# Graph layer: layer norm, ReLU, normalised neighbour sum, two linear maps, residual

A Trainium2 kernel in raw Bass, and a series of changes to it. Each change is traced through the code, then its result is given.

The kernel normalises node rows, applies ReLU, scales them by a degree factor and stores them in an internal `table`. GpSimd gathers table rows edge by edge in chunks of 128; on the quick path the first `EC` chunks are gathered from `x` instead and normalised afterwards. The tensor engine multiplies each chunk by a one-hot window built on Vector, and Vector adds the PSUM sums into `AG` and `SR`. Behind this walk each 128-node tile is finished: the sync engine loads `h_st` and `x_st`, the tensor engine transposes into `TURN`, the scalar engine copies to `hT` and stages the sums, and Vector combines `SELF`, `FIN` and the input rows into `o_st`. Counting semaphores order every hand-over, and a branch on `quick` selects a general path when edges fall outside their windows.

## The inputs

The reference program's inputs, by name, type and shape:

~~~text
x: float32 [12500, 128]
src: int32 [200000]
dst: int32 [200000]
L0_gnn_W: float32 [128, 256]
L0_gnn_b: float32 [128]
~~~

## The kernel

This version passes the check below. Parts that the changes do not touch are left out, as marked.

~~~python
import concourse.bass as bass
from concourse import mybir
from contextlib import ExitStack
def gnn_layer(nc, x, src, dst, W, b, out):
    f32, bf16, i32 = mybir.dt.float32, mybir.dt.bfloat16, mybir.dt.int32
    ALU = mybir.AluOpType
    ACT = mybir.ActivationFunctionType
    AX = mybir.AxisListType
    N, D = x.shape
    E = src.shape[0]
    P = 128
    TILES = -(-N // P)
    LAST_ROWS = N - (TILES - 1) * P
    SPC = 16
    STEP_E = SPC * P
    STEPS = -(-E // STEP_E)
    CH = STEPS * SPC
    REAL_CH = -(-E // P)
    LAST_CH = REAL_CH - (STEPS - 1) * SPC
    FULL_ROWS = E // STEP_E
    LIST_LOADS = 48 if FULL_ROWS >= 16 else 32
    TAIL_E = E - FULL_ROWS * STEP_E
    NPC = N * P // E
    GC = 8
    GROUPS = CH // GC
    WIN = P
    BACK = (WIN - NPC) // 2
    GW = WIN + NPC * (GC - 1)
    PAD = P // 2
    COLS = TILES * P + 2 * PAD
    ROW = D + 4
    EPS = 1e-5
    FAR = -32768.0
    BATCHES = 7
    PASSES = 7
    CUTS = [0] + [TILES // PASSES * (i + 1) - 1 for i in range(PASSES - 1)] + [TILES]
    ORDER = [6, 5, 0, 1, 2, 3, 4]
    EARLY = [6, 5]
    STAT_GROUPS = [(CUTS[5], CUTS[7]), (CUTS[0], CUTS[2]), (CUTS[2], CUTS[4]), (CUTS[4], CUTS[5])]
    DB, DA = 16, 12
    CB = 4
    PC = CH // PASSES
    PW = (PC // GC - 1) * 4 + DA
    HOT_PASSES = [(0, 2), (2, 4), (4, 6), (6, 7)]
    HPC = 2 * PC
    Q = COLS // DB
    ES = 6 if STEPS > 40 else 1
    EC, EG = ES * SPC, ES * SPC // GC
    ET = -(-((EG - 1) * NPC * GC - BACK + GW) // P)
    LATE = ES + EG + 2
    assert ET == ES + 1 and LATE + ET < STEPS - 1
    BOUNDS = [ES, ES + 1, ES + 2, ES + 3] + ([ES + EG - 1, ES + EG] if ES > 1 else []) + [ES + EG + 1, LATE, LATE + ET, STEPS - 1, STEPS]
    BOUNDS = sorted(set(BOUNDS))
    TQ = P // DB
# ... lines 55 to 58 left out
    table = nc.dram_tensor("table", (TILES * P, ROW), f32, kind="Internal").ap()
    ctx = ExitStack()
    with ctx:
        sb = lambda name, shape, dt: ctx.enter_context(nc.sbuf_tensor(name, shape, dt))
        sem = lambda name: ctx.enter_context(nc.semaphore(name))
        banks = [ctx.enter_context(nc.psum_tensor(f"bank{i}", [P, 512], f32)) for i in range(8)]
        AG = sb("AG", [P, max(COLS, TILES * ROW)], f32)
        SR = sb("SR", [P, COLS], f32)
        EX = sb("EX", [P, EC * ROW], f32)
        xrows = AG[:, 0:TILES * ROW].rearrange("p (t r) -> p t r", r=ROW)
        xall, H = xrows[:, :, 0:D], xrows
        ER = EX[:, :].rearrange("p (j r) -> p j r", r=ROW)
        SP_ROW = 96
        GO = sb("GO", [P, SPC * (ROW + WIN)], f32)
        raw0 = EC * ROW - 3 * STEP_E
        FREE = raw0 // ROW
# ... lines 75 to 100 left out
        edge_of_window = sb("edge_of_window", [P, 1], f32)
        outside = sb("outside", [P, 3], f32)
        flag = sb("flag", [1, 2], f32)
        flag_i = sb("flag_i", [1, 1], i32)
        place_i = sb("place_i", [P, 1], i32)
        place = sb("place", [P, 1], f32)
        lane_b = sb("lane_b", [64, 1], i32)
        diag = sb("diag", [64, CB], f32)
        pick = sb("pick", [64, 2 * P - DB], f32)
        step_node = sb("step_node", [P, STEPS], f32)
        chunk_node = sb("chunk_node", [P, SPC], f32)
        row_i = sb("row_i", [64, 1], i32)
        counting = sb("counting", [P, Q + PW * (CB + 1)], f32)
        cnt = counting[0:64, 0:Q]
        part = counting[0:64, Q:Q + PW]
        own = counting[0:64, Q + PW:Q + PW * (CB + 1)].rearrange("p (q c) -> p q c", c=CB)
        deg_sb = sb("deg_sb", [P, P], f32)
        deg = sb("deg", [P, TILES], f32)
        root = sb("root", [P, TILES], f32)
        norm = sb("norm", [P, TILES], f32)
        idx = sb("idx", [P, SPC], i32)
        G = GO[:, 0:SPC * ROW].rearrange("p (j r) -> p j r", r=ROW)
        OH = GO[:, SPC * ROW:SPC * (ROW + WIN)].rearrange("p (j n) -> p j n", n=WIN)
        waste = GO[:, 0:CH // 2].bitcast(bf16)
        h_st = sb("h_st", [P, ROW], f32)
        x_st = sb("x_st", [P, D], f32)
        a_st = sb("a_st", [P, P], f32)
        s_st = sb("s_st", [1, P], f32)
        hT = sb("hT", [P, P], f32)
        t1 = sb("t1", [P, D], f32)
        o_st = sb("o_st", [P, D], f32)
        grel = sb("grel", [P, GC], f32)
        early_raw, early_f = a_st[0:EC, :].bitcast(i32), hT[0:EC, :]
        early_idx = sb("early_idx", [P, EC], i32)
        tile_i = x_st[:, 0:EC].bitcast(i32)
        tile_f = deg_sb[:, 0:EC]
        wide = first[:, 0:GC * P]
        at_place = wide.bitcast(f32)
        early_oh = counting[:, 0:GC * WIN].rearrange("p (j n) -> p j n", n=WIN)
        found = stats[:, :, :].rearrange("p t k -> p (t k)")[:, 0:GC // 2 * TILES].rearrange("p (j t) -> p j t", t=TILES)
        e_stats = sb("e_stats", [P, GC, 6], f32)
        e_mean2, e_dif, e_var, e_std, e_rstd, e_norm, e_scl, e_off = (
# ... lines 143 to 233 left out
        sums_clear = sem("sums_clear")
        idx_ready = sem("idx_ready")
        waited = sem("waited")
        landed = [sem(f"landed{i}") for i in range(SPC)]
        hot = sem("hot")
        chunk_used = sem("chunk_used")
        group_added = sem("group_added")
        h_loaded = sem("h_loaded")
        x_loaded = sem("x_loaded")
        h_turned = sem("h_turned")
        hT_ready = sem("hT_ready")
        staged = sem("staged")
        fin_mm = sem("fin_mm")
        t1_done = sem("t1_done")
        out_ready = sem("out_ready")
        stored = sem("stored")
        SUM_A, SUM_B, SUM_E, LOOK, TURN, SELF, FIN, NODES = banks
        agg_ps = [SUM_A, SUM_B, SUM_E]
        s_ps = [bank[:, 256:512] for bank in agg_ps]
        def wait_prior(eng, what, value):
            if not (isinstance(value, int) and value == 0):
                eng.wait_ge(what, value)
        def walk(eng, step):
            for a, b in zip(BOUNDS, BOUNDS[1:]):
                if b - a == 1:
                    step(a, a)
                else:
                    with eng.Fori(a, b) as i:
                        step(i, a)
        look_group = lambda i, a: i - ES if a < ES + EG else None
        sum_group = lambda i, a: i - ES - 1 if ES < a <= ES + EG else None
        add_group = lambda i, a: i - ES - 2 if ES + 2 <= a < LATE else None
        done_tile = lambda i, a: i - 2 if a - 2 >= ET else None
        late_tile = lambda i, a: i - LATE if LATE <= a < LATE + ET else None
        def order(i, a):
            if a < LATE:
                return i - 2 - ET
            return LATE - 2 - ET + 2 * (i - LATE) if a < LATE + ET else i - 2
        def next_order(i, a):
            return order(i, a) + (2 if late_tile(i, a) is not None else 1)
        def rows_of(t):
            return LAST_ROWS if isinstance(t, int) and t == TILES - 1 else P
        def flag_value(eng):
            eng.wait_ge(flag_ready, 1)
            return eng.value_load(flag_i[0:1, 0:1], min_val=0, max_val=1)
        block = ctx.enter_context(nc.Block())
        @block.sync
        def _(sp):
            def load_list(raw, lst, list_in, pads):
                k = FULL_ROWS // 16 * 16
                if k:
                    sp.dma_start(raw[0:k, :], lst[0:k * STEP_E].rearrange("(s e) -> s e", e=STEP_E)).then_inc(list_in, 16)
                sp.wait_ge(edge_pads, pads)
                sp.dma_start(raw[k:FULL_ROWS, :], lst[k * STEP_E:FULL_ROWS * STEP_E].rearrange("(s e) -> s e", e=STEP_E)).then_inc(list_in, 16)
                sp.dma_start(raw[FULL_ROWS:STEPS, 0:TAIL_E], lst[FULL_ROWS * STEP_E:E].rearrange("(s e) -> s e", s=1)).then_inc(list_in, 16)
            sp.dma_start(early_raw, src[0:EC * P].rearrange("(c e) -> c e", e=P)).then_inc(early_in, 16)
            load_list(dst_raw, dst, dst_in, 1)
            for i in ORDER:
                t0, t1 = CUTS[i], min(CUTS[i + 1], TILES - 1)
                sp.dma_start(xall[:, t0:t1, :], row_of(x, t0, t1 - t0)).then_inc(x_in[i], 16)
                if t1 == TILES - 1:
                    sp.wait_ge(consts, 2)
                    sp.dma_start(xall[0:LAST_ROWS, TILES - 1, :], x[(TILES - 1) * P:N, :]).then_inc(x_in[i], 16)
                if i == 6:
                    load_list(src_raw, src, src_in, 2)
            sp.dma_start(w_in[:, :], W).then_inc(w_loaded, 16)
            sp.dma_start(brow[0:1, 0:D], b.rearrange("(a d) -> a d", a=1)).then_inc(w_loaded, 16)
            for i, rows, n in ((0, act_rows, 1), (1, act_rows, 2), (2, act_rows, 3), (3, act_rows, 4),
# ... lines 302 to 306 left out
            with sp.If(quick == 0):
                sp.dma_start(xall[:, 0:TILES - 1, :], row_of(x, 0, TILES - 1)).then_inc(x_again, 16)
                sp.dma_start(xall[0:LAST_ROWS, TILES - 1, :], x[(TILES - 1) * P:N, :]).then_inc(x_again, 16)
                sp.wait_ge(all_rows, 1)
                sp.dma_start(row_of(table, 0, TILES), H).then_inc(table_again, 16)
                sp.wait_ge(table_again, 16)
            def load_rows(t, n):
                r = rows_of(t)
                wait_prior(sp, h_turned, n)
                sp.dma_start(h_st[0:r, :], table[bass.ds(t * P, r), :]).then_inc(h_loaded, 16)
                wait_prior(sp, t1_done, n)
                sp.dma_start(x_st[0:r, :], x[bass.ds(t * P, r), :]).then_inc(x_loaded, 16)
            def store_rows(t, n):
                r = rows_of(t)
                sp.wait_ge(out_ready, n + 1)
                sp.dma_start(out[bass.ds(t * P, r), :], o_st[0:r, :]).then_inc(stored, 16)
            def step(i, a):
                t, late = done_tile(i, a), late_tile(i, a)
                if t is None:
                    return
                n = order(i, a)
                if late is not None:
                    load_rows(late, n + 1)
                    store_rows(t, n)
                    load_rows(i - 1, n + 2)
                    store_rows(late, n + 1)
                else:
                    load_rows(i - 1, n + 1)
                    store_rows(t, n)
# ... lines 336 to 341 left out
            with sp.Else():
                load_rows(0, 0)
                with sp.Fori(0, TILES - 2) as t:
                    load_rows(t + 1, t + 1)
                    store_rows(t, t)
                load_rows(TILES - 1, TILES - 1)
                store_rows(TILES - 2, TILES - 2)
                store_rows(TILES - 1, TILES - 1)
            sp.wait_ge(stored, 16 * TILES)
        @block.gpsimd
        def _(pool):
            pool.memset(ident[:, :], 0.0).then_inc(pool_step, 1)
            pool.wait_ge(pool_step, 1)
            pool.affine_select(out=ident[:, :], in_=ident[:, :], compare_op=ALU.not_equal, fill=1.0, base=0,
                               pattern=[[-1, P]], channel_multiplier=1).then_inc(consts, 1)
            pool.memset(xall[:, TILES - 1, :], 0.0).then_inc(consts, 1)
            pool.iota(a_first_i[:, :], pattern=[[-NPC * GC // DB, 2]], base=PAD // DB,
                      channel_multiplier=-2 * NPC * GC // DB).then_inc(consts, 1)
            pool.iota(nodes_i[:, :], pattern=[[1, WIN]], base=0, channel_multiplier=0).then_inc(consts, 1)
            pool.iota(place_i[:, :], pattern=[[0, 1]], base=0, channel_multiplier=1).then_inc(consts, 1)
            pool.memset(brow[0:1, D:D + 1], 1.0).then_inc(consts, 1)
            pool.wait_ge(early_ready, 1)
            for c in range(EC):
                if c == FREE:
                    pool.wait_ge(src_turned, 4)
                    pool.wait_ge(digits_turned, 4)
                    pool.sem_inc(waited)
                pool.indirect_dma_start(ER[:, c, 0:D], None, x[:, :],
                                        bass.IndirectOffsetOnAxis(ap=early_idx[:, c:c + 1], axis=0)).then_inc(early_landed, 16)
            quick = flag_value(pool)
            pool.wait_ge(table_done, 16 * BATCHES)
            def gather(j):
                pool.indirect_dma_start(G[:, j, :], None, table[:, :],
                                        bass.IndirectOffsetOnAxis(ap=idx[:, j:j + 1], axis=0)).then_inc(landed[j], 16)
            with pool.If(quick == 1):
                def step(i, a):
                    for j in range(LAST_CH if a == STEPS - 1 else SPC):
                        if j % GC == 0:
                            pool.wait_ge(idx_ready, 2 * (i - ES) + j // GC + 1)
                            pool.sem_inc(waited)
                        if a > ES and j % 4 == 0:
                            pool.wait_ge(chunk_used, (i - ES - 1) * SPC + j + 4)
                            pool.sem_inc(waited)
                        gather(j)
                walk(pool, step)
            with pool.Else():
                pool.wait_ge(table_again, 16)
                pool.wait_ge(all_rows, 1)
                pool.memset(AG[:, :], 0.0).then_inc(sums_clear, 1)
                pool.wait_ge(sums_clear, 1)
                pool.memset(SR[SP_ROW:SP_ROW + 1, :], 0.0).then_inc(sums_clear, 1)
                with pool.Fori(0, GROUPS) as g:
                    pool.wait_ge(idx_ready, g + 1)
                    pool.wait_ge(all_summed, g * TILES + 1)
                    pool.sem_inc(waited)
                    for j in range(GC):
                        gather(j)
        @block.scalar
        def _(act):
# ... lines 401 to 416 left out
            act.wait_ge(dst_in, LIST_LOADS)
            nc.scalar.copy(dst_f, dst_raw).then_inc(dst_float, 1)
            act.wait_ge(src_in, LIST_LOADS)
            nc.scalar.copy(src_f, src_raw).then_inc(src_float, 1)
            def deviations(g):
                s = slice(*STAT_GROUPS[g])
                act.wait_ge(var_ready, g + 1)
                nc.scalar.activation(std[:, s], var[:, s], ACT.Sqrt).then_inc(std_ready, 1)
            def roots(i, n):
                s = slice(CUTS[i], CUTS[i + n])
                act.wait_ge(deg_ready, i + n)
                nc.scalar.activation(root[:, s], deg[:, s], ACT.Sqrt).then_inc(root_ready, 1)
            def normalize(i, scale, offset, ready):
                for t in range(CUTS[i], CUTS[i + 1]):
                    last = nc.scalar.activation(H[:, t, 0:D], xall[:, t, :], ACT.Relu,
                                                scale=scale[:, t:t + 1], bias=offset[:, t:t + 1])
                last.then_inc(ready, 1)
# ... lines 434 to 459 left out
            normalize(3, scl, off, act_rows)
            act.wait_ge(w_turned, 1)
            nc.scalar.copy(wT[:, :], banks[6][:, 0:2 * D]).then_inc(w_ready, 1)
            roots(4, 2)
# ... lines 464 to 468 left out
            def hand_idx(i, half):
                nc.scalar.copy(idx[:, half * GC:(half + 1) * GC],
                               srci[:, bass.ds(i * SPC + half * GC, GC)]).then_inc(idx_ready, 1)
            def turned_h(t, n):
                r = rows_of(t)
                act.wait_ge(h_turned, n + 1)
                nc.scalar.copy(hT[:, 0:r], TURN[:, 0:r]).then_inc(hT_ready, 1)
            def stage(t, n, adds, added=group_added):
                act.wait_ge(added, adds)
                wait_prior(act, fin_mm, n)
                nc.scalar.copy(a_st[:, :], AG[:, bass.ds(t * P + PAD, P)])
                nc.scalar.copy(s_st[:, :], SR[SP_ROW:SP_ROW + 1, bass.ds(t * P + PAD, P)]).then_inc(staged, 1)
            with act.If(quick == 1):
                def load_wide(e):
                    act.dma_start(wide, src[bass.ds(e * GC * P, GC * P)].rearrange("(o e) -> o e", o=1)
                                  .broadcast_to([P, GC * P])).then_inc(wide_in, 16)
                def early_rows(e):
                    act.wait_ge(e_scl_ready, e + 1)
                    wait_prior(act, e_used, GC * e)
                    nc.scalar.copy(ER[:, 0:GC, D:D + 1].rearrange("p j o -> p (j o)"), e_norm[:, :])
                    for j in range(GC):
                        last = nc.scalar.activation(ER[:, j, 0:D], ER[:, bass.ds(GC * e + j, 1), 0:D].rearrange("p o d -> p (o d)"),
                                                    ACT.Relu, scale=e_scl[:, j:j + 1], bias=e_off[:, j:j + 1])
                    last.then_inc(e_rows, 1)
                def step(i, a):
                    e, late, ahead = look_group(i, a), late_tile(i, a), a < STEPS - 1
                    if done_tile(i, a) is not None:
                        turned_h(i - 2, order(i, a))
                    if late is not None:
                        turned_h(late, order(i, a) + 1)
                        stage(late, order(i, a) + 1, EG, e_added)
                    if sum_group(i, a) is not None:
                        early_rows(sum_group(i, a))
                    if ahead:
                        act.wait_ge(chunk_used, (i - ES) * SPC + GC)
                        hand_idx(i + 1, 0)
                    if e is not None:
                        act.wait_ge(e_var_ready, e + 1)
                        nc.scalar.activation(e_std[:, :], e_var[:, :], ACT.Sqrt).then_inc(e_std_ready, 1)
                    if a - 1 >= ET:
                        stage(i - 1, next_order(i, a), 2 * i + 1 - EG)
                    if ahead:
                        act.wait_ge(chunk_used, (i - ES + 1) * SPC)
                        hand_idx(i + 1, 1)
                    if a + 1 < ES + EG and e is not None:
                        act.wait_ge(looked_up, 2 * (e + 1))
                        load_wide(e + 1)
                load_wide(0)
                hand_idx(ES, 0)
                hand_idx(ES, 1)
                walk(act, step)
                turned_h(TILES - 2, TILES - 2)
                stage(TILES - 1, TILES - 1, GROUPS - EG)
                turned_h(TILES - 1, TILES - 1)
            with act.Else():
                act.wait_ge(all_norm, 1)
                nc.scalar.activation(root[:, :], deg[:, :], ACT.Sqrt).then_inc(all_norm, 1)
                act.wait_ge(all_scaled, 1)
                act.wait_ge(table_done, 16 * BATCHES)
                act.wait_ge(x_again, 32)
                with act.Fori(0, TILES) as t:
                    nc.scalar.activation(H[:, bass.ds(t, 1), 0:D].rearrange("p o d -> p (o d)"),
                                         xall[:, bass.ds(t, 1), :].rearrange("p o d -> p (o d)"), ACT.Relu,
                                         scale=scl[:, bass.ds(t, 1)], bias=off[:, bass.ds(t, 1)]).then_inc(tile_again, 1)
                act.wait_ge(tile_again, TILES)
                act.sem_inc(all_rows)
                with act.Fori(0, GROUPS) as g:
                    act.wait_ge(all_summed, g * TILES + 1)
                    nc.scalar.copy(idx[:, 0:GC], srci[:, bass.ds(g * GC, GC)]).then_inc(idx_ready, 1)
                stage(0, 0, GROUPS * TILES + 1, all_added)
                turned_h(0, 0)
# ... lines 540 to 543 left out
                turned_h(TILES - 1, TILES - 1)
        @block.vector
        def _(dve):
            count = [0]
            def link(ins):
                count[0] += 1
                ins.then_inc(dve_step, 1)
                dve.wait_ge(dve_step, count[0])
            V = nc.vector
            tail = slice(FULL_ROWS // 32 * 32, STEPS)
            V.memset(dst_raw[tail, TAIL_E:STEP_E], N - 1).then_inc(edge_pads, 1)
            V.memset(src_raw[tail, TAIL_E:STEP_E], 0).then_inc(edge_pads, 1)
            dve.wait_ge(early_in, 16)
            V.tensor_copy(early_f, early_raw).then_inc(early_float, 1)
            V.memset(cnt[:, :], 0.0)
            dve.wait_ge(consts, 4)
            V.memset(edge_of_window[:, :], -(WIN - 1.0))
            V.tensor_copy(ident_b[:, :], ident[:, :])
            V.tensor_copy(nodes[:, :], nodes_i[:, :])
            V.tensor_copy(a_first[:, :], a_first_i[:, :]).then_inc(consts_float, 1)
            dve.wait_ge(dst_in, LIST_LOADS)
            V.tensor_single_scalar(b_i, dst_raw, DB - 1, ALU.bitwise_and).then_inc(b_split, 1)
            V.tensor_single_scalar(a_i, dst_raw, 4, ALU.logical_shift_right).then_inc(a_split, 1)
            def statistics(i):
                dve.wait_ge(x_in[i], 16 if i < BATCHES - 1 else 32)
                for t in range(CUTS[i], CUTS[i + 1]):
                    last = V.bn_stats(stats[:, t, :], xall[:, t, :])
                return last
            def variances(i):
                s = slice(*STAT_GROUPS[i])
                V.tensor_tensor(mean2[:, s], stats[:, s, 1], stats[:, s, 4], ALU.add)
                V.tensor_tensor(dif[:, s], stats[:, s, 1], stats[:, s, 4], ALU.subtract)
                link(V.tensor_tensor(var[:, s], stats[:, s, 2], stats[:, s, 5], ALU.add))
                V.tensor_scalar(var[:, s], var[:, s], 1.0 / D, EPS, ALU.mult, ALU.add)
                link(V.scalar_tensor_tensor(out=dif[:, s], in0=dif[:, s], scalar=0.25, in1=dif[:, s],
                                            op0=ALU.mult, op1=ALU.mult))
                V.tensor_tensor(var[:, s], var[:, s], dif[:, s], ALU.add).then_inc(var_ready, 1)
            def scales(i):
                s = slice(*STAT_GROUPS[i])
                dve.wait_ge(std_ready, i + 1)
                link(V.reciprocal(rstd[:, s], std[:, s]))
                V.scalar_tensor_tensor(out=nmr[:, s], in0=mean2[:, s], scalar=-0.5, in1=rstd[:, s],
                                       op0=ALU.mult, op1=ALU.mult).then_inc(ln_ready, 1)
            def hot_digits(n):
                p0, p1 = HOT_PASSES[n]
# ... lines 589 to 597 left out
            def cut_pass(i):
# ... lines 599 to 603 left out
                if i:
                    dve.wait_ge(cnt_added, i)
                V.tensor_tensor(cnt[:, q0:q0 + PW], cnt[:, q0:q0 + PW], part[:, :], ALU.add).then_inc(cnt_added, 1)
            def degrees(i):
                dve.wait_ge(deg_turned, i + 1)
                s = slice(CUTS[i], CUTS[i + 1])
                V.tensor_single_scalar(deg[:, s], banks[7][:, s], 1.0, ALU.max).then_inc(deg_ready, 1)
# ... lines 611 to 616 left out
                    V.tensor_tensor(off[:, s], nmr[:, s], norm[:, s], ALU.mult)
                V.tensor_copy(H[:, s, D:ROW], norm[:, s].unsqueeze(2).broadcast_to([P, CUTS[i + n] - CUTS[i], ROW - D])
                              ).then_inc(scale_ready, 1)
            def scale_rows(i, n):
                s = slice(CUTS[i], CUTS[i + 1])
                dve.wait_ge(pre_ready, n)
                V.tensor_tensor(H[:, s, 0:D], H[:, s, 0:D], norm[:, s].unsqueeze(2).broadcast_to([P, CUTS[i + 1] - CUTS[i], D]),
                                ALU.mult).then_inc(dve_rows, 1)
            link(statistics(6))
            dve.wait_ge(consts, 6)
            V.tensor_single_scalar(row_i[:, :], place_i[0:64, :], 2, ALU.logical_shift_right)
            link(V.tensor_single_scalar(lane_b[:, :], place_i[0:64, :], CB - 1, ALU.bitwise_and))
            V.tensor_tensor(diag[:, :], lane_b[:, :].broadcast_to([64, CB]), nodes_i[0:64, 0:CB], ALU.is_equal)
            V.tensor_copy(place[:, :], place_i[:, :])
            dve.wait_ge(early_ready, 1)
            V.tensor_single_scalar(tile_i[:, :], early_idx[:, :], 7, ALU.logical_shift_right).then_inc(early_tiles, 1)
            dve.wait_ge(early_tiles, 1)
            V.tensor_copy(tile_f[:, :], tile_i[:, :])
            V.memset(pick[:, :], 0.0)
            V.tensor_scalar(step_node[:, :], nodes[:, 0:STEPS], float(NPC * SPC), -float(BACK), ALU.mult, ALU.add)
            link(V.tensor_single_scalar(chunk_node[:, :], nodes[:, 0:SPC], float(NPC), ALU.mult))
            V.tensor_tensor(pick[:, P - DB:P], row_i[:, :].broadcast_to([64, DB]), nodes_i[0:64, 0:DB], ALU.is_equal)
            link(V.tensor_tensor(first[:, :].rearrange("p (s j) -> p s j", j=SPC),
                                 step_node[:, :].unsqueeze(2).broadcast_to([P, STEPS, SPC]),
                                 chunk_node[:, :].unsqueeze(1).broadcast_to([P, STEPS, SPC]), ALU.add))
            rel_v = rel[:, :].rearrange("p (s j) -> p j s", j=SPC)
            first_v = first[:, :].rearrange("p (s j) -> p j s", j=SPC)
            for k in range(4):
                dve.wait_ge(dst_turned, k + 1)
                last = V.tensor_tensor(rel_v[:, 4 * k:4 * k + 4, :],
                                       banks[4 + k][:, 0:4 * STEPS].rearrange("p (j s) -> p j s", j=4),
                                       first_v[:, 4 * k:4 * k + 4, :], ALU.subtract)
            last.then_inc(rel_ready, 1)
            link(statistics(5))
# ... lines 651 to 680 left out
            V.memset(rel[P // 2:P, REAL_CH - 1:REAL_CH], FAR)
            V.memset(rel[:, REAL_CH:CH], FAR).then_inc(outside_summed, 1)
            scales(3)
            cut_pass(4)
# ... lines 685 to 700 left out
            with dve.If(quick == 0):
                dve.sem_inc(own_general)
                V.tensor_tensor(n_i, rel[:, :], first[:, :], ALU.add).then_inc(own_general, 1)
                dve.wait_ge(own_general, 2)
                V.tensor_single_scalar(lo_i, n_i, P - 1, ALU.bitwise_and)
# ... lines 706 to 720 left out
                dve.wait_ge(all_norm, 2)
                V.reciprocal(norm[:, :], root[:, :]).then_inc(all_norm, 1)
                dve.wait_ge(all_norm, 3)
                dve.wait_ge(table_done, 16 * BATCHES)
                V.tensor_tensor(scl[:, :], rstd[:, :], norm[:, :], ALU.mult)
                V.tensor_tensor(off[:, :], nmr[:, :], norm[:, :], ALU.mult)
                V.tensor_copy(H[:, :, D:ROW], norm[:, :].unsqueeze(2).broadcast_to([P, TILES, ROW - D])).then_inc(all_scaled, 1)
            V.tensor_copy(NODES[:, 0:WIN], nodes[:, :]).then_inc(bank_nodes, 1)
            dve.wait_ge(bank_nodes, 1)
            def finish(t, n):
                r = rows_of(t)
                dve.wait_ge(fin_mm, n + 1)
                dve.wait_ge(x_loaded, 16 * (n + 1))
                V.scalar_tensor_tensor(out=t1[0:r, :], in0=SELF[0:r, 0:D], scalar=FIN[0:r, D:D + 1], in1=x_st[0:r, :],
                                       op0=ALU.mult, op1=ALU.add).then_inc(t1_done, 1)
                dve.wait_ge(t1_done, n + 1)
                wait_prior(dve, stored, 16 * n)
                V.scalar_tensor_tensor(out=o_st[0:r, :], in0=FIN[0:r, 0:D], scalar=norm[0:r, bass.ds(t, 1)],
                                       in1=t1[0:r, :], op0=ALU.mult, op1=ALU.add).then_inc(out_ready, 1)
            with dve.If(quick == 1):
                clear = EG * NPC * GC + PAD - BACK + GW - NPC * GC
                dve.wait_ge(table_done, 16 * BATCHES)
                V.memset(AG[:, 0:clear], 0.0)
                V.memset(SR[SP_ROW:SP_ROW + 1, 0:clear], 0.0).then_inc(sums_clear, 1)
                dve.wait_ge(sums_clear, 1)
                def hots(i, half, k, prior):
                    for j in range(half * GC, half * GC + k):
                        if prior and j % 4 == 0:
                            dve.wait_ge(chunk_used, (i - ES - 1) * SPC + j + 4)
                        V.tensor_scalar(OH[:, j, :], NODES[:, 0:WIN], rel[:, bass.ds(i * SPC + j, 1)], None,
                                        ALU.is_equal).then_inc(hot, 1)
                def add(g, half, k=GC, prior=True):
                    w = WIN + NPC * (k - 1)
                    at = g * (NPC * GC) + PAD - BACK
# ... lines 755 to 764 left out
                LINKS = 7
                def mine(ins, e, c):
                    ins.then_inc(early_step, 1)
                    dve.wait_ge(early_step, e * LINKS + c)
                def early_places(e):
                    dve.wait_ge(wide_in, 16 * (e + 1))
                    mine(V.tensor_single_scalar(wide, wide, P - 1, ALU.bitwise_and), e, 1)
                    V.tensor_scalar(at_place, wide, place[:, 0:1], None, ALU.is_equal).then_inc(place_ready, 1)
                def early_variances(e):
                    for j in range(GC):
# ... lines 775 to 780 left out
                    mine(V.scalar_tensor_tensor(out=e_dif[:, :], in0=e_dif[:, :], scalar=0.25, in1=e_dif[:, :],
                                                op0=ALU.mult, op1=ALU.mult), e, 4)
                    V.tensor_tensor(e_var[:, :], e_var[:, :], e_dif[:, :], ALU.add).then_inc(e_var_ready, 1)
                def early_norms(e, half):
                    dve.wait_ge(looked_up, 2 * e + half + 1)
# ... lines 786 to 795 left out
                def early_scales(e):
                    dve.wait_ge(e_std_ready, e + 1)
                    mine(V.reciprocal(e_rstd[:, :], e_std[:, :]), e, 7)
                    V.tensor_tensor(e_scl[:, :], e_rstd[:, :], e_norm[:, :], ALU.mult).then_inc(e_scaled, 1)
                    dve.wait_ge(e_scaled, e + 1)
                    V.scalar_tensor_tensor(out=e_off[:, :], in0=e_mean2[:, :], scalar=-0.5, in1=e_scl[:, :],
                                           op0=ALU.mult, op1=ALU.mult).then_inc(e_scl_ready, 1)
                def early_hots(e):
                    wait_prior(dve, e_used, GC * e)
                    V.tensor_tensor(early_oh[:, :, :], NODES[:, 0:WIN].unsqueeze(1).broadcast_to([P, GC, WIN]),
                                    rel[:, bass.ds(GC * e, GC)].unsqueeze(2).broadcast_to([P, GC, WIN]),
                                    ALU.is_equal).then_inc(e_hot, 1)
                def early_add(e):
                    at = e * (NPC * GC) + PAD - BACK
                    dve.wait_ge(e_used, GC * (e + 1))
                    dve.wait_ge(group_added, 2)
                    wait_prior(dve, e_added, e)
                    V.tensor_tensor(AG[:, bass.ds(at, GW)], AG[:, bass.ds(at, GW)], SUM_E[:, 0:GW], ALU.add)
                    V.tensor_tensor(SR[SP_ROW:SP_ROW + 1, bass.ds(at, GW)], SR[SP_ROW:SP_ROW + 1, bass.ds(at, GW)],
                                    s_ps[2][SP_ROW:SP_ROW + 1, 0:GW], ALU.add).then_inc(e_added, 1)
                def step(i, a):
                    k, prior = LAST_CH if a == STEPS - 1 else SPC, a > ES
                    e, late = look_group(i, a), late_tile(i, a)
                    hots(i, 0, min(k, GC), prior)
                    if prior:
                        add(2 * i - 1, 1, GC, True)
                    if add_group(i, a) is not None:
                        early_add(add_group(i, a))
                    if sum_group(i, a) is not None:
                        early_hots(sum_group(i, a))
                    if e is not None:
                        early_places(e)
                        if a == ES:
                            dve.wait_ge(early_landed, 16 * EC)
                        early_variances(e)
                    hots(i, 1, k - GC, prior)
                    if done_tile(i, a) is not None:
                        finish(i - 2, order(i, a))
                    if e is not None:
                        early_norms(e, 0)
                    if late is not None:
                        finish(late, order(i, a) + 1)
                    add(2 * i, 0, GC, prior)
                    if e is not None:
                        early_norms(e, 1)
                        early_scales(e)
# ... lines 842 to 845 left out
            with dve.Else():
# ... lines 847 to 849 left out
                with dve.Fori(0, GROUPS) as g:
                    dve.wait_ge(all_hot, g * TILES + 1)
                    dve.wait_ge(grel_ready, g * (TILES + 1) + 1)
                    V.tensor_tensor(grel[:, :], rel[:, bass.ds(g * GC, GC)], first[:, bass.ds(g * GC, GC)],
                                    ALU.add).then_inc(grel_ready, 1)
                    with dve.Fori(0, TILES) as w:
                        visit = g * TILES + w
# ... lines 857 to 861 left out
                        dve.wait_ge(all_hot, visit + 2)
                        V.tensor_single_scalar(grel[:, :], grel[:, :], -float(P), ALU.add).then_inc(grel_ready, 1)
                        dve.wait_ge(all_summed, visit + 2)
                        dve.wait_ge(all_added, visit + 1)
# ... lines 866 to 874 left out
        def _(pe):
            T = nc.tensor
# ... lines 877 to 937 left out
            for k in range(2):
                last = T.transpose(banks[6][:, k * D:(k + 1) * D], w_in[:, k * D:(k + 1) * D], ident[:, :])
            last.then_inc(w_turned, 1)
            count_passes(3)
            turn_counts(6)
            quick = flag_value(pe)
            with pe.If(quick == 0):
                pe.sem_inc(all_counted)
                def count_group(g, start):
                    pe.wait_ge(all_hot_ready, g + 1)
                    for j in range(GC):
                        last = T.matmul(banks[4][:, 0:P], hot_hi[:, j, :], hot_lo[:, j, :],
                                        start=start and j == 0, stop=False, skip_group_check=True)
                    last.then_inc(all_counted, 1)
# ... lines 952 to 955 left out
                T.transpose(banks[7][:, 0:TILES], deg_sb[0:TILES, :], ident[0:TILES, 0:TILES]).then_inc(deg_turned, 1)
            def turn_tile(t, n):
                r = rows_of(t)
                pe.wait_ge(h_loaded, 16 * (n + 1))
                T.transpose(TURN[:, 0:r], h_st[0:r, 0:D], ident[0:r, 0:r]).then_inc(h_turned, 1)
            def finish_tile(t, n):
                r = rows_of(t)
                pe.wait_ge(hT_ready, n + 1)
                pe.wait_ge(staged, n + 1)
                wait_prior(pe, out_ready, n)
                T.matmul(SELF[0:r, 0:D], hT[:, 0:r], wT[:, 0:D], start=True, stop=True)
                T.matmul(FIN[0:r, 0:D + 1], s_st[0:1, 0:r], brow[0:1, :], start=True, stop=False, skip_group_check=True)
                T.matmul(FIN[0:r, 0:D], a_st[:, 0:r], wT[:, D:2 * D], start=False, stop=True,
                         skip_group_check=True).then_inc(fin_mm, 1)
            def sum_chunk(agg, s_out, j, start, stop, rows=G, onehot=OH):
                T.matmul(agg, rows[:, j, 0:D], onehot[:, j, :], start=start, stop=stop, skip_group_check=True)
                return T.matmul(s_out, rows[:, j, D - SP_ROW:D + 1], onehot[:, j, :], start=False, stop=stop, skip_group_check=True)
            pe.wait_ge(w_ready, 1)
            with pe.If(quick == 1):
                def look_up(e, half):
                    pe.wait_ge(place_ready, e + 1)
                    wait_prior(pe, picked, 2 * e + half)
                    for j in range(GC // 2):
                        c = half * (GC // 2) + j
                        last = T.matmul(LOOK[:, j * TILES:(j + 1) * TILES], at_place[:, c * P:(c + 1) * P], norm[:, :],
                                        start=(j == 0), stop=(j == GC // 2 - 1), skip_group_check=True)
                    last.then_inc(looked_up, 1)
                def early_sum(e, jj):
                    if jj == 0:
                        pe.wait_ge(e_rows, e + 1)
                        pe.wait_ge(e_hot, e + 1)
                        wait_prior(pe, e_added, e)
                    c0 = NPC * jj
                    sum_chunk(SUM_E[:, c0:c0 + WIN], s_ps[2][0:SP_ROW + 1, c0:c0 + WIN], jj, jj == 0, jj == GC - 1,
                              ER, early_oh).then_inc(e_used, 1)
                def step(i, a):
                    k = LAST_CH if a == STEPS - 1 else SPC
                    late, n = late_tile(i, a), order(i, a)
                    for j in range(k):
                        half, jj = j // GC, j % GC
                        if jj == 0 and a > ES:
                            pe.wait_ge(group_added, 2 * (i - ES) - 1 + half)
                        pe.wait_ge(landed[j], 16 * (i - ES + 1))
                        pe.wait_ge(hot, (i - ES) * SPC + j + 1)
                        c0 = NPC * jj
                        stop = jj == GC - 1 or j == k - 1
                        last = sum_chunk(agg_ps[half][:, c0:c0 + WIN],
                                         s_ps[half][0:SP_ROW + 1, c0:c0 + WIN], j, jj == 0, stop)
                        last.then_inc(chunk_used, 1)
                        if j == 0 and done_tile(i, a) is not None:
                            turn_tile(i - 2, n)
                        if j == 3 and done_tile(i, a) is not None:
                            finish_tile(i - 2, n)
                        if late is not None and j == 4:
                            turn_tile(late, n + 1)
                        if late is not None and j == 6:
                            finish_tile(late, n + 1)
                        if look_group(i, a) is not None and j in (5, 11):
                            look_up(look_group(i, a), j // GC)
                        if sum_group(i, a) is not None and j >= GC:
                            early_sum(sum_group(i, a), jj)
                walk(pe, step)
                for t in (TILES - 2, TILES - 1):
                    turn_tile(t, t)
                    finish_tile(t, t)
            with pe.Else():
                pe.sem_inc(all_summed)
                with pe.Fori(0, GROUPS) as g:
                    for j in range(GC):
                        pe.wait_ge(landed[j], 16 * (g + 1))
                    pe.sem_inc(waited)
                    with pe.Fori(0, TILES) as w:
                        visit = g * TILES + w
                        pe.wait_ge(all_added, visit + 1)
# ... lines 1030 to 1040 left out
def kernel(x, src, dst, L0_gnn_W, L0_gnn_b):
# ... lines 1042 to 1046 left out
    for name, a in (("x", x), ("src", src), ("dst", dst), ("W", L0_gnn_W), ("b", L0_gnn_b)):
        a = np.ascontiguousarray(a)
        arrays[f"in_{name}"] = a
        args.append(nc.dram_tensor(f"in_{name}", a.shape, mybir.dt.from_np(a.dtype), kind="ExternalInput").ap())
    out = nc.dram_tensor("out_nodes", args[0].shape, mybir.dt.float32, kind="ExternalOutput").ap()
# ... lines 1052 to 1055 left out
~~~

## The check

Each version is built for the chip and then run in the instruction-level simulator with its race detector on. The run must end, and the outputs must be finite and agree with the reference within bounds. A version can fail by a data race (a PSUM bank conflict among them), a semaphore race, a deadlock, NaN or inf, wrong values, a read of memory that it has not written, or a refusal by the build. The simulator fills memory that was never written with NaN and refuses most reads of bytes that still belong to an earlier tile.

## Change 1, to the kernel above

~~~diff
--- before.py
+++ after.py
@@ -130,6 +130,7 @@
         t1 = sb("t1", [P, D], f32)
         o_st = sb("o_st", [P, D], f32)
         grel = sb("grel", [P, GC], f32)
+        x_last, o_last = w_in[:, 0:D], w_in[:, D:2 * D]
         early_raw, early_f = a_st[0:EC, :].bitcast(i32), hT[0:EC, :]
         early_idx = sb("early_idx", [P, EC], i32)
         tile_i = x_st[:, 0:EC].bitcast(i32)
@@ -240,6 +241,7 @@
         group_added = sem("group_added")
         h_loaded = sem("h_loaded")
         x_loaded = sem("x_loaded")
+        x_last_in = sem("x_last_in")
         h_turned = sem("h_turned")
         hT_ready = sem("hT_ready")
         staged = sem("staged")
@@ -271,8 +273,9 @@
             return LATE - 2 - ET + 2 * (i - LATE) if a < LATE + ET else i - 2
         def next_order(i, a):
             return order(i, a) + (2 if late_tile(i, a) is not None else 1)
+        is_last = lambda t: isinstance(t, int) and t == TILES - 1
         def rows_of(t):
-            return LAST_ROWS if isinstance(t, int) and t == TILES - 1 else P
+            return LAST_ROWS if is_last(t) else P
         def flag_value(eng):
             eng.wait_ge(flag_ready, 1)
             return eng.value_load(flag_i[0:1, 0:1], min_val=0, max_val=1)
@@ -314,12 +317,16 @@
                 r = rows_of(t)
                 wait_prior(sp, h_turned, n)
                 sp.dma_start(h_st[0:r, :], table[bass.ds(t * P, r), :]).then_inc(h_loaded, 16)
-                wait_prior(sp, t1_done, n)
-                sp.dma_start(x_st[0:r, :], x[bass.ds(t * P, r), :]).then_inc(x_loaded, 16)
+                if is_last(t):
+                    sp.wait_ge(w_turned, 1)
+                else:
+                    wait_prior(sp, t1_done, n)
+                sp.dma_start((x_last if is_last(t) else x_st)[0:r, :], x[bass.ds(t * P, r), :]).then_inc(
+                    x_last_in if is_last(t) else x_loaded, 16)
             def store_rows(t, n):
                 r = rows_of(t)
                 sp.wait_ge(out_ready, n + 1)
-                sp.dma_start(out[bass.ds(t * P, r), :], o_st[0:r, :]).then_inc(stored, 16)
+                sp.dma_start(out[bass.ds(t * P, r), :], (o_last if is_last(t) else o_st)[0:r, :]).then_inc(stored, 16)
             def step(i, a):
                 t, late = done_tile(i, a), late_tile(i, a)
                 if t is None:
@@ -505,6 +512,8 @@
                     if e is not None:
                         act.wait_ge(e_var_ready, e + 1)
                         nc.scalar.activation(e_std[:, :], e_var[:, :], ACT.Sqrt).then_inc(e_std_ready, 1)
+                    if a == STEPS - 1:
+                        turned_h(TILES - 2, TILES - 2)
                     if a - 1 >= ET:
                         stage(i - 1, next_order(i, a), 2 * i + 1 - EG)
                     if ahead:
@@ -517,9 +526,8 @@
                 hand_idx(ES, 0)
                 hand_idx(ES, 1)
                 walk(act, step)
-                turned_h(TILES - 2, TILES - 2)
+                turned_h(TILES - 1, TILES - 1)
                 stage(TILES - 1, TILES - 1, GROUPS - EG)
-                turned_h(TILES - 1, TILES - 1)
             with act.Else():
                 act.wait_ge(all_norm, 1)
                 nc.scalar.activation(root[:, :], deg[:, :], ACT.Sqrt).then_inc(all_norm, 1)
@@ -729,13 +737,18 @@
             dve.wait_ge(bank_nodes, 1)
             def finish(t, n):
                 r = rows_of(t)
+                x_t, o_t = (x_last, o_last) if is_last(t) else (x_st, o_st)
                 dve.wait_ge(fin_mm, n + 1)
-                dve.wait_ge(x_loaded, 16 * (n + 1))
-                V.scalar_tensor_tensor(out=t1[0:r, :], in0=SELF[0:r, 0:D], scalar=FIN[0:r, D:D + 1], in1=x_st[0:r, :],
+                if is_last(t):
+                    dve.wait_ge(x_last_in, 16)
+                else:
+                    dve.wait_ge(x_loaded, 16 * (n + 1))
+                V.scalar_tensor_tensor(out=t1[0:r, :], in0=SELF[0:r, 0:D], scalar=FIN[0:r, D:D + 1], in1=x_t[0:r, :],
                                        op0=ALU.mult, op1=ALU.add).then_inc(t1_done, 1)
                 dve.wait_ge(t1_done, n + 1)
-                wait_prior(dve, stored, 16 * n)
-                V.scalar_tensor_tensor(out=o_st[0:r, :], in0=FIN[0:r, 0:D], scalar=norm[0:r, bass.ds(t, 1)],
+                if not is_last(t):
+                    wait_prior(dve, stored, 16 * n)
+                V.scalar_tensor_tensor(out=o_t[0:r, :], in0=FIN[0:r, 0:D], scalar=norm[0:r, bass.ds(t, 1)],
                                        in1=t1[0:r, :], op0=ALU.mult, op1=ALU.add).then_inc(out_ready, 1)
             with dve.If(quick == 1):
                 clear = EG * NPC * GC + PAD - BACK + GW - NPC * GC
~~~

The last tile's input and output rows get their own buffers inside `w_in`, and the scalar engine's last `turned_h` and `stage` calls are reordered. Two things are to be checked: whether each reordered `turned_h` can finish without depending on a later `stage` and overwrites `hT` only after its last read, and whether all reads of `w_in` precede writes to `x_last` and `o_last`.

In the last step `turned_h(TILES - 2, TILES - 2)` precedes `stage(i - 1, ...)` and waits for `h_turned` at TILES - 1. The tensor engine raises that after its walk. Before it stands `finish_tile` of TILES - 3, which needs `staged` at TILES - 2, raised one step earlier. `h_turned` at TILES follows `finish_tile(TILES - 2, ...)`, whose `staged` at TILES - 1 comes from the last step's stage. Neither copy needs a later stage. The preceding tile's `SELF` matmul, the last reader of `hT`, is issued before the transpose awaited. MATMULs complete in program order, as the Trainium skill's page "TensorE: Matmul & The Clock Gate" states, so that read is over.

`w_in` is read by two transposes, the second raising `w_turned`. The sync engine waits for it before loading `x_last`. Vector writes `o_last` after `fin_mm` at TILES and `x_last_in` at 16, both behind the transposes. `x_loaded` loses only the last tile's 16, and the other tiles ask for no more than 16 * (TILES - 1). The store of `o_last` waits for `out_ready` at TILES.

Verdict: it passes the check.

Result: the version passed the check.

## Change 2, on top of change 1

~~~diff
--- before.py
+++ after.py
@@ -1023,14 +1023,16 @@
                             turn_tile(late, n + 1)
                         if late is not None and j == 6:
                             finish_tile(late, n + 1)
+                        if a == STEPS - 1 and j == k - 2:
+                            turn_tile(TILES - 2, TILES - 2)
                         if look_group(i, a) is not None and j in (5, 11):
                             look_up(look_group(i, a), j // GC)
                         if sum_group(i, a) is not None and j >= GC:
                             early_sum(sum_group(i, a), jj)
                 walk(pe, step)
-                for t in (TILES - 2, TILES - 1):
-                    turn_tile(t, t)
-                    finish_tile(t, t)
+                finish_tile(TILES - 2, TILES - 2)
+                turn_tile(TILES - 1, TILES - 1)
+                finish_tile(TILES - 1, TILES - 1)
             with pe.Else():
                 pe.sem_inc(all_summed)
                 with pe.Fori(0, GROUPS) as g:
~~~

The tensor engine's `turn_tile` for tile `TILES - 2` moves from after the walk into the last step, at chunk `k - 2`. Two things are to be checked: whether `h_loaded` can reach `16 * (TILES - 1)` without needing anything the tensor engine issues after that wait, and whether `TURN` and `hT` are overwritten only after the preceding tile's contents have been consumed.

In the last step i is STEPS - 1. The walk ends with tile i - 2, and the code after it takes TILES - 2 and TILES - 1, so i - 2 is TILES - 3. The last `stage` awaits GROUPS - EG sums, so the last group has chunks, k exceeds GC = 8 and k - 2 is at least 7. `h_loaded` reaches 16 * (TILES - 1) through `load_rows(i - 1, n + 1)`, which waits for `h_turned` at TILES - 2; `turn_tile(i - 2, n)` at j == 0 raises it. Earlier on the sync queue, the store of TILES - 4 needs `finish_tile` from the previous step. All of this is issued before chunk k - 2.

`finish_tile` of TILES - 3 at j == 3 waits for `hT_ready` at TILES - 2, so `TURN` has been copied out before the moved transpose. The scalar engine overwrites `hT` only at `h_turned` TILES - 1, raised by a transpose behind the `SELF` matmul that reads `hT`. After the walk, `finish_tile(TILES - 2, ...)` waits for `hT_ready` at TILES - 1 before `turn_tile(TILES - 1, ...)` reuses `TURN`.

Verdict: it passes the check.

Result: the version passed the check.

## Change 3, on top of change 2

~~~diff
--- before.py
+++ after.py
@@ -526,8 +526,9 @@
                 hand_idx(ES, 0)
                 hand_idx(ES, 1)
                 walk(act, step)
+                turned_h(TILES - 2, TILES - 2)
+                stage(TILES - 1, TILES - 1, GROUPS - EG)
                 turned_h(TILES - 1, TILES - 1)
-                stage(TILES - 1, TILES - 1, GROUPS - EG)
             with act.Else():
                 act.wait_ge(all_norm, 1)
                 nc.scalar.activation(root[:, :], deg[:, :], ACT.Sqrt).then_inc(all_norm, 1)
~~~

After the walk, the scalar engine now calls `turned_h` for `TILES - 2`, then `stage` for `TILES - 1`, then `turned_h` for `TILES - 1`. Two things are to be checked: whether `hT_ready` rises exactly once per tile, so that `finish_tile` for `TILES - 1` reads that tile's `hT`, and whether each copy from `TURN` to `hT` is ordered against the tensor engine's accesses to both.

In the version it starts from, the last step already calls `turned_h(TILES - 2, TILES - 2)` under `if a == STEPS - 1:`, which brings `hT_ready` to TILES - 1. The added call after the walk repeats it and raises `hT_ready` to TILES; the final `turned_h` makes TILES + 1. `finish_tile(TILES - 1, ...)` waits for TILES, so the repeat satisfies it. `staged` at TILES is raised before the scalar engine reaches the last copy, so the matmul can read tile TILES - 2 in `hT`.

The race on `hT` comes earlier. The repeat waits for `h_turned` at TILES - 1, the value the first copy already saw. Between them `stage` waits for `group_added` and for `fin_mm` at TILES - 2. That `fin_mm` belongs to tile TILES - 3 and vouches only for `hT_ready` at TILES - 2. No wait covers the first copy's completion, so the second write to `hT` is unordered against the first. Nor is it ordered against the `SELF` matmul of TILES - 2, which needs the `staged` increment issued just ahead of the repeat.

Verdict: it fails with a data race.

Result: the version failed with a data race.

~~~text
RaceCondition: Single-core race (core 0)
WRITE(hT) without proper synchronization with prior op WRITE(hT) which is Activation instruction #728, but this WRITE is only synchronized with Activation instructions through #727.
Prior Instruction I-1908 : ACT TensorCopy wait:S[h_turned]>=97 out=[dt.float32@hT_set:[[128, 128], [1, 128]]] in=[dt.float32@bank4_set:[[512, 128], [1, 128]]]  update:S[hT_ready]++1
Current Instruction I-1914 : ACT TensorCopy wait:S[h_turned]>=97 out=[dt.float32@hT_set:[[128, 128], [1, 128]]] in=[dt.float32@bank4_set:[[512, 128], [1, 128]]]  update:S[hT_ready]++1
~~~
